# A change to a kernel

A Trainium2 kernel in Tile for eight cores. Each change is traced through the code before it is run; then its result is given, and at the end why.

## The inputs

From the reference program:

~~~python
kernel_name = 'mk_adaln_d1_jaxref_r8_3c0ce7'
~~~

The reference program's inputs, by name, type and shape, before any split over the cores:

~~~text
L0_attn_hidden_states: bfloat16 [1, 2048, 256]
L0_attn_in_proj_w: bfloat16 [1024, 256]
L0_attn_conv_w: bfloat16 [512, 1, 4]
L0_attn_conv_b: bfloat16 [512]
L0_attn_x_proj_w: bfloat16 [160, 512]
L0_attn_dt_proj_w: bfloat16 [512, 128]
L0_attn_dt_proj_b: bfloat16 [512]
L0_attn_A_log: bfloat16 [512, 16]
L0_attn_D: bfloat16 [512]
L0_attn_out_proj_w: bfloat16 [256, 512]
L0_ffn_gate_w: bfloat16 [64, 256]
L0_ffn_gu_w: bfloat16 [64, 128, 256]
L0_ffn_dp_w: bfloat16 [64, 256, 64]
L0_ffn_sh_gate_w: bfloat16 [64, 256]
L0_ffn_sh_up_w: bfloat16 [64, 256]
L0_ffn_sh_down_w: bfloat16 [256, 64]
L0_ffn_sh_gate1_w: bfloat16 [1, 256]
L0_c: bfloat16 [1, 256]
L0_wmod: bfloat16 [256, 1536]
~~~

## The kernel

This version passes the check below.

~~~python
import concourse.bass as bass
from concourse import mybir
from contextlib import ExitStack
F = mybir.ActivationFunctionType
A = mybir.AluOpType
AX = mybir.AxisListType
f32 = mybir.dt.float32
bf = mybir.dt.bfloat16
hf = mybir.dt.float16
NCH = 4
CH = 512
YS = 1024.0
LA = 8
PLAN = {18.5: [0], 19: [0], 19.5: [0], 20: [0], 20.5: [0], 21: [0], 22: [0], 22.5: [0], 23: [0], 23.5: [0], 24: [0], 24.5: [0],
        25: [0], 25.5: [0], 26: [0], 26.5: [0], 27: [0], 27.5: [0], 28: [0], 29: [0], 30: [0], 30.5: [1], 31: [0], 31.5: [1], 32: [0, 1], 32.5: [1]}
TAIL = [0, 0, 0, 0, 0, 0] + [1] * 12 + [2, 1] * 6
def input_shard_spec():
    X = ("core_a", "core_b", "hbm")
    return {
        "L0_ffn_gu_w": (X, None, None),
        "L0_ffn_dp_w": (X, None, None),
        "L0_attn_A_log": (X, None),
        "L0_attn_D": (X,),
    }
def kernel(tc, ins, outs):
    nc = tc.nc
    out = outs[0]
    v, s, g_, pe = nc.vector, nc.scalar, nc.gpsimd, nc.tensor
    x_in = ins["L0_attn_hidden_states"]
    pid = nc.partition_id()
    with ExitStack() as st:
        cst = st.enter_context(tc.sbuf_pool(name="cst", bufs=1))
        dram = st.enter_context(tc.tile_pool(name="dram", bufs=1, space=bass.MemoryType.DRAM))
        sp = st.enter_context(tc.sbuf_pool(name="sc", bufs=3))
        ap_ = st.enter_context(tc.sbuf_pool(name="ap", bufs=LA + 1))
        bp = st.enter_context(tc.sbuf_pool(name="bp", bufs=4))
        hp = st.enter_context(tc.sbuf_pool(name="hp", bufs=10))
        dtep = st.enter_context(tc.sbuf_pool(name="dtep", bufs=2))
        fw = st.enter_context(tc.sbuf_pool(name="fw", bufs=1))
        frx = ExitStack()
        fr = frx.enter_context(tc.sbuf_pool(name="fr", bufs=1))
        def T(shape, dt, name):
            return cst.tile(shape, dt, name=name)
        def FT(shape, dt, name):
            return fr.tile(shape, dt, name=name)
        wgu = [T([128, 8, 2, 512], bf, "wgu%d" % p) for p in range(2)]
        wdn = T([128, 8, 4, 256], bf, "wdn")
        dt_r = T([64, 8, 256], hf, "dt_r")
        us_r = T([64, 8, 256], hf, "us_r")
        sg_r = T([64, 8, 256], hf, "sg_r")
        Bb = T([128, 8, 256], hf, "Bb")
        Cb = T([128, 8, 256], hf, "Cb")
        y_r = [T([64, 8, 64], hf, "y_r%d" % c) for c in range(NCH)]
        NB = [128, 64, 64]
        o_r = [dram.tile([NB[b], 8, 256], bf, name="o_r%d" % b) for b in range(3)]
        sh_outs = [w[:] for w in wgu] + [wdn[:], dt_r[:], us_r[:], sg_r[:], Bb[:], Cb[:]] + [y[:] for y in y_r] + [o[:] for o in o_r]
        st.enter_context(tc.manual_schedule())
        xt = FT([128, 2, 256], bf, "xt")
        nc.sync.dma_start(out=xt[:], in_=x_in[0, bass.ds(pid * 256, 256), :].rearrange("(i p) h -> p i h", p=128))
        xh = FT([4, 256], bf, "xh")
        nc.sync.dma_start(out=xh[:], in_=x_in[0, bass.ds((pid * 256 + 2044) % 2048, 4), :])
        c_t = FT([128, 2], bf, "c_t")
        nc.scalar.dma_start(out=c_t[:], in_=ins["L0_c"][:, :].rearrange("o (k p) -> p (o k)", p=128))
        wmod = FT([128, 2, 1536], bf, "wmod")
        wmv = ins["L0_wmod"][:, :].rearrange("(k p) m -> p k m", p=128)
        nc.scalar.dma_start(out=wmod[:, :, 0:512], in_=wmv[:, :, 0:512])
        ipw = FT([128, 2, 4, 256], bf, "ipw")
        nc.sync.dma_start(out=ipw[:], in_=ins["L0_attn_in_proj_w"][:, :].rearrange("(t p m) h -> p t m h", t=2, m=4))
        xw = ins["L0_attn_x_proj_w"]
        xpw = FT([128, 512], bf, "xpw")
        nc.sync.dma_start(out=xpw[:], in_=xw[0:128, :])
        xpb = FT([32, 512], bf, "xpb")
        nc.sync.dma_start(out=xpb[:], in_=xw[128:160, :])
        dpw = FT([128, 4, 128], bf, "dpw")
        nc.sync.dma_start(out=dpw[:], in_=ins["L0_attn_dt_proj_w"][:, :].rearrange("(p m) r -> p m r", m=4))
        nc.sync.dma_start(out=wmod[:, :, 512:1536], in_=wmv[:, :, 512:1536])
        gun = fw.tile([128, 4, 2, 256], bf, name="gun")
        guv = ins["L0_ffn_gu_w"][:, :, :].rearrange("(p e) (t i) h -> t e i p h", e=2, t=2)
        for t in range(2):
            for e in range(2):
                nc.sync.dma_start(out=gun[64 * e:64 * e + 64, :, t, :], in_=guv[t, e])
        dpn = fw.tile([128, 2, 8, 64], bf, name="dpn")
        for m in range(2):
            nc.sync.dma_start(out=dpn[:, m], in_=ins["L0_ffn_dp_w"][:, 128 * m:128 * m + 128, :].rearrange("e p i -> p e i"))
        opw = fw.tile([128, 2, 512], bf, name="opw")
        nc.sync.dma_start(out=opw[:], in_=ins["L0_attn_out_proj_w"][:, :].rearrange("(m p) c -> p m c", p=128))
        xb = T([128, 3, 256], bf, "xb")
        xv = x_in[0, :, :].rearrange("(c r j) f -> r j c f", c=4, r=8)
        for h in range(2):
            nc.sync.dma_start(out=xb[64 * h:64 * h + 64, 0:1, :], in_=xv[bass.ds(pid, 1), :, h:h + 1, :].squeeze(0))
            nc.sync.dma_start(out=xb[64 * h:64 * h + 64, 1:3, :], in_=xv[bass.ds(pid, 1), :, 2:4, :].squeeze(0))
        idf = T([128, 128], f32, "idf")
        g_.memset(idf[:], 0.0)
        mhalf = T([128, 4], f32, "mhalf")
        g_.memset(mhalf[:], -0.5)
        g_.affine_select(out=idf[:], in_=idf[:], compare_op=A.not_equal, fill=1.0, base=0, pattern=[[-1, 128]], channel_multiplier=1)
        cw = FT([128, 4, 4], bf, "cw")
        g_.dma_start(out=cw[:], in_=ins["L0_attn_conv_w"][:, 0, :].rearrange("(p m) k -> p m k", m=4))
        wz = FT([128, 512], bf, "wz")
        v.memset(wz[:], 0.0)
        dum = FT([128, 1], f32, "dum")
        s.activation(dum[:], mhalf[:, 0:1], F.Silu)
        idb = T([128, 128], bf, "idb")
        v.tensor_copy(idb[:], idf[:])
        idh = T([128, 128], hf, "idh")
        v.tensor_copy(idh[:], idf[:])
        cbr = FT([128, 2, 4], bf, "cbr")
        g_.dma_start(out=cbr[:, 0, :], in_=ins["L0_attn_conv_b"][:].rearrange("(p m) -> p m", m=4))
        g_.dma_start(out=cbr[:, 1, :], in_=ins["L0_attn_dt_proj_b"][:].rearrange("(p m) -> p m", m=4))
        selbc = FT([32, 256], bf, "selbc")
        g_.tensor_copy(selbc[:].rearrange("k (q d n) -> k q d n", q=2, d=8),
                       idb[0:32, 0:32].rearrange("k (q n) -> k q n", q=2).unsqueeze(2).broadcast_to([32, 2, 8, 16]))
        msk = T([128, 8], f32, "msk")
        g_.memset(msk[:, 0:1], 0.0)
        g_.memset(msk[:, 1:8], 1.0)
        mv = FT([128, 3, 2], f32, "mv")
        g_.memset(mv[:], 1.0)
        on1 = T([64, 1], hf, "on1")
        g_.memset(on1[:], 1.0)
        cbf = FT([128, 2, 4], f32, "cbf")
        g_.tensor_copy(cbf[:], cbr[:])
        zr = T([128, 120], bf, "zr")
        g_.memset(zr[:], 0.0)
        al = FT([64, 16], bf, "al")
        g_.dma_start(out=al[:], in_=ins["L0_attn_A_log"][:, :])
        cc = st.enter_context(tc.collective(replica_groups=[list(range(8))], shared_outs=sh_outs, sems=16))
        sems = list(cc.sems)
        def xch(dst, src, **kw):
            sm = sems.pop(0)
            inc = cc.remote_dma_broadcast_einops(dst, src, remote_sem=sm, **kw)
            cc.wait_inc(sm, inc, acquire=[dst])
        PAT = "R (S a) b c -> S (a b) R c"
        AG = "R p f -> S p R f"
        fps = ExitStack()
        pp = fps.enter_context(tc.psum_pool(name="ps0", bufs=1))
        ppt = fps.enter_context(tc.psum_pool(name="pst", bufs=2))
        ppf = fps.enter_context(tc.psum_pool(name="psf", bufs=4))
        def trans(srcs, idn=idb):
            p = ppt.tile([128, 1024], bf, name="ptr")
            o = 0
            for a, M, K in srcs:
                pe.transpose(p[0:M, o:o + K], a, idn[0:K, 0:K])
                o += K
            return p
        def fp():
            return ppf.tile([128, 512], f32, name="pf")
        pw0 = fp()
        def warm(n):
            for i in range(n):
                pe.matmul(pw0[:], wz[:, 0:128], wz[:], start=True, stop=True)
        warm(16)
        st6 = FT([128, 3, 6], f32, "st6")
        for i in range(2):
            v.bn_stats(st6[:, i, :], xt[:, i, :])
        v.bn_stats(st6[0:4, 2, :], xh[:])
        for i in range(2):
            v.bn_aggr(mv[:, i, :], st6[:, i, :])
        v.bn_aggr(mv[0:4, 2, :], st6[0:4, 2, :])
        scf = FT([128, 2], f32, "scf")
        s.activation(scf[:], c_t[:], F.Silu)
        sc3 = FT([128, 2, 3], bf, "sc3")
        r1 = FT([128, 2], f32, "r1")
        r2 = FT([128, 2], f32, "r2")
        ve = FT([128, 3], f32, "ve")
        v.tensor_copy(sc3[:, :, 0], scf[:])
        v.tensor_scalar(ve[:], mv[:, :, 1], 1e-5, None, A.add)
        rs = FT([128, 3], f32, "rs")
        g_.tensor_tensor(rs[:], ve[:], mhalf[:, 0:3], A.pow)
        v.tensor_tensor(r1[:], scf[:], sc3[:, :, 0], A.subtract)
        v.tensor_copy(sc3[:, :, 1], r1[:])
        v.tensor_tensor(r2[:], r1[:], sc3[:, :, 1], A.subtract)
        v.tensor_copy(sc3[:, :, 2], r2[:])
        cdg = FT([128, 4, 4, 128], bf, "cdg")
        g_.affine_select(out=cdg[:].rearrange("p m k c -> p (m k) c"), in_=cw[:].rearrange("p m k -> p (m k)").unsqueeze(2).broadcast_to([128, 16, 128]),
                         compare_op=A.is_equal, fill=0.0, base=0, pattern=[[0, 16], [-1, 128]], channel_multiplier=1)
        sel = T([64, 1024], hf, "sel")
        g_.affine_select(out=sel[:].rearrange("k (m n) -> k m n", n=16), in_=on1[:].unsqueeze(2).broadcast_to([64, 64, 16]),
                         compare_op=A.is_equal, fill=0.0, base=0, pattern=[[-1, 64], [0, 16]], channel_multiplier=1)
        dD = FT([64, 1], bf, "dD")
        g_.dma_start(out=dD[:], in_=ins["L0_attn_D"][:].unsqueeze(1))
        gwn = fw.tile([65, 256], bf, name="gwn")
        g_.dma_start(out=gwn[0:64, :], in_=ins["L0_ffn_gate_w"][:, :])
        g_.dma_start(out=gwn[64:65, :], in_=ins["L0_ffn_sh_gate1_w"][:, :])
        shn = fw.tile([128, 256], bf, name="shn")
        g_.dma_start(out=shn[0:64, :], in_=ins["L0_ffn_sh_gate_w"][:, :])
        g_.dma_start(out=shn[64:128, :], in_=ins["L0_ffn_sh_up_w"][:, :])
        sdn = fw.tile([128, 2, 64], bf, name="sdn")
        g_.dma_start(out=sdn[:], in_=ins["L0_ffn_sh_down_w"][:, :].rearrange("(m p) i -> p m i", p=128))
        mod = T([128, 6, 2], f32, "mod")
        modf = mod[:].rearrange("p a b -> p (a b)")
        def mods(lo, hi):
            pm = pp.tile([128, 8, 3], f32, name="pm")
            for m in range(lo, hi):
                for k in range(2):
                    pe.matmul(pm[:, m - lo, :], wmod[:, k, 128 * m:128 * m + 128], sc3[:, k, :], start=(k == 0), stop=(k == 1))
            v.tensor_reduce(modf[:, lo:hi], pm[:, 0:hi - lo, :], axis=AX.X, op=A.add)
        ipT = FT([128, 2, 2, 512], bf, "ipT")
        pi = [trans([(ipw[:, t, m, 128 * k:128 * k + 128], 128, 128) for k in range(2) for m in range(4)]) for t in range(2)]
        s.copy(ipT[:, 0].rearrange("p k m -> p (k m)"), pi[0][:])
        xn = FT([128, 2, 256], hf, "xn")
        xnh = FT([4, 256], hf, "xnh")
        for i in range(2):
            v.tensor_scalar(xn[:, i, :], xt[:, i, :], mv[:, i, 0:1], rs[:, i:i + 1], A.subtract, A.mult)
        mods(0, 4)
        ca1 = FT([128, 2], f32, "ca1")
        v.tensor_scalar(ca1[:], mod[:, 1, :], 1.0, None, A.add)
        v.tensor_scalar(xnh[:], xh[:], mv[0:4, 2, 0:1], rs[0:4, 2:3], A.subtract, A.mult)
        pT = pp.tile([128, 2, 264], hf, name="pT")
        hT = FT([128, 2, 260], hf, "hT")
        for k in range(2):
            for i in range(2):
                pe.transpose(pT[:, k, 4 + 128 * i:132 + 128 * i], xn[:, i, 128 * k:128 * k + 128], idh[:])
        for k in range(2):
            pe.transpose(pT[:, k, 260:264], xnh[:, 128 * k:128 * k + 128], idh[0:4, 0:4])
        for k in range(2):
            v.tensor_scalar(hT[:, k, 4:260], pT[:, k, 4:260], ca1[:, k:k + 1], mod[:, 0, k:k + 1], A.mult, A.add)
        hh = FT([128, 2, 4], f32, "hh")
        for k in range(2):
            v.tensor_scalar(hh[:, k, :], pT[:, k, 260:264], ca1[:, k:k + 1], mod[:, 0, k:k + 1], A.mult, A.add)
        v.tensor_scalar(hT[:, :, 0:4], hh[:], msk[:, bass.ds(pid, 1)], None, A.mult)
        s.copy(ipT[:, 1].rearrange("p k m -> p (k m)"), pi[1][:])
        xpv = xpw[:].rearrange("r (p m) -> r m p", m=4)
        xbv = xpb[:].rearrange("r (p m) -> r m p", m=4)
        xpT = FT([128, 4, 128], bf, "xpT")
        xbT = FT([128, 4, 256], bf, "xbT")
        dtT = FT([128, 512], bf, "dtT")
        px_ = trans([(xpv[:, m, :], 128, 128) for m in range(4)] + [(dpw[:, m, :], 128, 128) for m in range(4)])
        warm(2)
        uu = FT([128, 4, 260], hf, "uu")
        for m in range(4):
            p = fp()
            for k in range(2):
                pe.matmul(p[:, 0:256], ipT[:, 0, k, 128 * m:128 * m + 128], hT[:, k, 4:260], start=(k == 0), stop=(k == 1))
            for k in range(2):
                pe.matmul(p[:, 256:260], ipT[:, 0, k, 128 * m:128 * m + 128], hT[:, k, 0:4], start=(k == 0), stop=(k == 1))
            if m % 2:
                s.copy(uu[:, m, 4:260], p[:, 0:256])
                s.copy(uu[:, m, 0:4], p[:, 256:260])
            else:
                v.tensor_copy(uu[:, m, 4:260], p[:, 0:256])
                v.tensor_copy(uu[:, m, 0:4], p[:, 256:260])
        v.tensor_copy(xpT[:].rearrange("p a b -> p (a b)"), px_[:, 0:512])
        v.tensor_copy(dtT[:], px_[:, 512:1024])
        pbs = []
        for h in range(2):
            pb = fp()
            for m in (2 * h, 2 * h + 1):
                pe.matmul(pb[:, 256 * (m % 2):256 * (m % 2) + 256], xbv[:, m, :], selbc[:], start=True, stop=True)
            v.tensor_copy(xbT[:, 2 * h:2 * h + 2, :].rearrange("p a b -> p (a b)"), pb[:])
        us = FT([128, 4, 256], hf, "us")
        sg = FT([128, 4, 256], hf, "sg")
        dt = FT([128, 4, 256], hf, "dt")
        for h in range(2):
            p = fp()
            for mm in range(2):
                m = 2 * h + mm
                for k in range(2):
                    pe.matmul(p[:, 256 * mm:256 * mm + 256], ipT[:, 1, k, 128 * m:128 * m + 128], hT[:, k, 4:260], start=(k == 0), stop=(k == 1))
            s.activation(sg[:, 2 * h:2 * h + 2, :].rearrange("p m t -> p (m t)"), p[:], F.Silu)
        for m in range(4):
            p = fp()
            for k in range(4):
                pe.matmul(p[:, 0:256], cdg[:, m, k, :], uu[:, m, k + 1:k + 257], start=(k == 0), stop=(k == 3))
            s.activation(us[:, m, :], p[:, 0:256], F.Silu, bias=cbf[:, 0, m:m + 1])
        xch(us_r[:], us[:], rearrange=PAT)
        px = fp()
        for k in range(4):
            pe.matmul(px[:, 0:256], xpT[:, k, :], us[:, k, :], start=(k == 0), stop=(k == 3))
        dtr = FT([128, 256], hf, "dtr")
        v.tensor_copy(dtr[:], px[:, 0:256])
        pbc = fp()
        Bl = FT([128, 256], hf, "Bl")
        Cl = FT([128, 256], hf, "Cl")
        for q in range(2):
            for k in range(4):
                pe.matmul(pbc[:, 256 * q:256 * q + 256], xbT[:, k, 128 * q:128 * q + 128], us[:, k, :], start=(k == 0), stop=(k == 3))
        for m in range(4):
            p = fp()
            pe.matmul(p[:, 0:256], dtT[:, 128 * m:128 * m + 128], dtr[:], start=True, stop=True)
            s.activation(dt[:, m, :], p[:, 0:256], F.Softplus, bias=cbf[:, 1, m:m + 1])
        v.tensor_scalar(Bl[:], pbc[:, 0:256], 1.0 / 32.0, None, A.mult)
        xch(Bb[:], Bl[:], repeat=AG)
        xch(dt_r[:], dt[:], rearrange=PAT)
        v.tensor_scalar(Cl[:], pbc[:, 256:512], 1.0 / 32.0, None, A.mult)
        xch(Cb[:], Cl[:], repeat=AG)
        xch(sg_r[:], sg[:], rearrange=PAT)
        r0 = FT([128, 8], f32, "r0")
        v.tensor_reduce(r0[:], idf[:].rearrange("p (d n) -> p d n", n=16), axis=AX.X, op=A.add)
        v.tensor_copy(zr[:, 56:64], r0[:])
        mn = FT([128, 16], f32, "mn")
        v.tensor_reduce(mn[:], idf[:].rearrange("p (d n) -> p n d", n=16), axis=AX.X, op=A.add)
        stk = T([128, 64], f32, "stk")
        v.tensor_tensor(stk[:], idf[:, 0:64], idf[:, 64:128], A.add)
        alh = FT([64, 16], hf, "alh")
        v.tensor_copy(alh[:], al[:])
        pA = pp.tile([128, 8, 16], f32, name="pm")
        for g in range(8):
            pe.matmul(pA[:, g, :], sel[:, 128 * g:128 * g + 128], alh[:], start=True, stop=True)
        am = FT([128, 8, 16], f32, "am")
        v.tensor_tensor(am[:], pA[:], mn[:].unsqueeze(1).broadcast_to([128, 8, 16]), A.mult)
        alc = FT([128, 8], f32, "alc")
        v.tensor_reduce(alc[:], am[:], axis=AX.X, op=A.add)
        ae = FT([128, 8], f32, "ae")
        s.activation(ae[:], alc[:], F.Exp)
        Acol = T([128, 8], f32, "Acol")
        v.tensor_scalar(Acol[:], ae[:], -1.0, None, A.mult)
        dDf = FT([64, 1], f32, "dDf")
        v.tensor_copy(dDf[:], dD[:])
        dgD = T([64, 64], bf, "dgD")
        v.tensor_scalar(dgD[:], idb[0:64, 0:64], dDf[:], 1.0 / YS, A.mult, A.mult)
        ogu = [T([128, 2, 512], bf, "ogu%d" % h) for h in range(2)]
        for h in range(2):
            p = trans([(gun[:, 2 * h + p_, t, 128 * k:128 * k + 128], 128, 128) for p_ in range(2) for t in range(2) for k in range(2)])
            (s.copy if h else v.tensor_copy)(ogu[h][:].rearrange("p a b -> p (a b)"), p[:])
        mods(4, 12)
        cb1 = T([128, 2], f32, "cb1")
        v.tensor_scalar(cb1[:], mod[:, 4, :], 1.0, None, A.add)
        gab = []
        for i, q in enumerate((2, 5)):
            t1 = FT([128, 2], f32, "gt1%d" % i)
            t2 = FT([128, 2], f32, "gt2%d" % i)
            gg = T([128, 2], f32, "gg%d" % i)
            v.scalar_tensor_tensor(t1[:], mod[:, q, :], -1.0, mod[:, q, :], A.mult, A.max)
            v.tensor_scalar(t2[:], mod[:, q, :], 0.0, 2.0, A.is_ge, A.mult)
            v.tensor_scalar(t1[:], t1[:], 0.25, None, A.max)
            v.scalar_tensor_tensor(gg[:], t2[:], -1.0, t1[:], A.add, A.mult)
            gab.append(gg)
        ga, gb = gab
        fps.close()
        Bf = Bb[:].rearrange("p r t -> p (r t)")
        Cf = Cb[:].rearrange("p r t -> p (r t)")
        dtf = dt_r[:].rearrange("p r t -> p (r t)")
        usf = us_r[:].rearrange("p r t -> p (r t)")
        sgf = sg_r[:].rearrange("p r t -> p (r t)")
        frx.close()
        sx = ExitStack()
        mo = st.enter_context(tc.sbuf_pool(name="mo", bufs=1))
        mo2 = st.enter_context(tc.sbuf_pool(name="mo2", bufs=2))
        ppm = st.enter_context(tc.psum_pool(name="psm", bufs=1))
        ppg = st.enter_context(tc.psum_pool(name="psg", bufs=3))
        ppd = st.enter_context(tc.psum_pool(name="psd", bufs=2))
        ppy = st.enter_context(tc.psum_pool(name="psy", bufs=1))
        dtu_r = cst.tile([64, 2048], hf, name="dtu_r")
        dte, aq, bq, hq, py = {}, {}, {}, {}, {}
        def mul_dtu(t0, t1):
            v.tensor_tensor(dtu_r[:, t0:t1], dtf[:, t0:t1], usf[:, t0:t1], A.mult)
        def load_dte(c):
            t0 = c * CH
            t = dtep.tile([128, 8, CH], hf, name="dte")
            for g in range(8):
                nc.sync.dma_start(out=t[:, g, :], in_=dtu_r[8 * g:8 * g + 8, t0:t0 + CH].unsqueeze(1).broadcast_to([8, 16, CH]))
            dte[c] = t
        def exp_u(i):
            c, g = divmod(i, 8)
            pd = ppd.tile([128, CH], f32, name="pd")
            pe.matmul(pd[:], sel[:, 128 * g:128 * g + 128], dtf[:, c * CH:(c + 1) * CH], start=True, stop=True)
            aq[i] = ap_.tile([128, CH], f32, name="a")
            s.activation(aq[i][:], pd[:], F.Exp, scale=Acol[:, g:g + 1])
        def b_u(i):
            c, g = divmod(i, 8)
            bq[i] = bp.tile([128, CH], hf, name="b")
            g_.tensor_tensor(bq[i][:], dte[c][:, g, :], Bf[:, c * CH:(c + 1) * CH], A.mult)
        def sc_u(i):
            c, g = divmod(i, 8)
            t0, t1 = c * CH, (c + 1) * CH
            hq[i] = hp.tile([128, CH], hf, name="h")
            v.tensor_tensor_scan(hq[i][:], aq.pop(i)[:], bq.pop(i)[:], 0.0 if c == 0 else hq[i - 8][:, CH - 1:CH], A.mult, A.add)
        def c_u(i):
            c, g = divmod(i, 8)
            t0, t1 = c * CH, (c + 1) * CH
            if g == 0:
                py[c] = ppy.tile([64, CH], f32, name="py")
                pe.matmul(py[c][:], dgD[:], usf[:, t0:t1], start=True, stop=False)
            hc = sp.tile([128, CH], hf, name="hc")
            v.tensor_tensor(hc[:], hq[i][:], Cf[:, t0:t1], A.mult)
            pe.matmul(py[c][:], zr[:, 56 - 8 * g:120 - 8 * g], hc[:], start=False, stop=(g == 7))
        def y_u(c):
            yg = mo2.tile([64, CH], hf, name="yg")
            v.tensor_tensor(yg[:], py[c][:], sgf[:, c * CH:(c + 1) * CH], A.mult)
            xch(y_r[c][:], yg[:], rearrange="R p (S j) -> S p R j")
        def trans2(srcs):
            p = ppg.tile([128, 1024], bf, name="pg")
            o = 0
            for a, M, K in srcs:
                pe.transpose(p[0:M, o:o + K], a, idb[0:K, 0:K])
                o += K
            return p
        odn = T([128, 4, 256], bf, "odn")
        woT = T([64, 8, 256], bf, "woT")
        gwT = T([128, 2, 65], f32, "gwT")
        shT = T([128, 2, 128], bf, "shT")
        sdT = T([64, 256], bf, "sdT")
        def prep():
            dpg = fw.tile([128, 2, 512], bf, name="dpg")
            for m in range(2):
                v.tensor_scalar(dpg[:, m, :], dpn[:, m].rearrange("p e i -> p (e i)"), gb[:, m:m + 1], None, A.mult)
            yield
            p = trans2([(dpg[:, m, 128 * p_:128 * p_ + 128], 128, 128) for p_ in range(4) for m in range(2)])
            s.copy(odn[:].rearrange("p a b -> p (a b)"), p[:])
            yield
            og = fw.tile([128, 2, 512], bf, name="og")
            for m in range(2):
                v.tensor_scalar(og[:, m, :], opw[:, m, :], ga[:, m:m + 1], None, A.mult)
            yield
            for h in range(2):
                yield
                p = trans2([(og[:, m, 64 * R:64 * R + 64], 64, 128) for R in range(4 * h, 4 * h + 4) for m in range(2)])
                s.copy(woT[:, 4 * h:4 * h + 4, :].rearrange("p r h -> p (r h)"), p[0:64, :])
            yield
            p = ppg.tile([128, 1024], bf, name="pg")
            for k in range(2):
                pe.transpose(p[:, 66 * k:66 * k + 65], gwn[:, 128 * k:128 * k + 128], idb[0:65, 0:65])
                pe.transpose(p[:, 256 + 128 * k:384 + 128 * k], shn[:, 128 * k:128 * k + 128], idb[:])
            for k in range(2):
                s.copy(gwT[:, k, :], p[:, 66 * k:66 * k + 65])
            s.copy(shT[:].rearrange("p k m -> p (k m)"), p[:, 256:512])
            yield
            sdg = fw.tile([128, 2, 64], bf, name="sdg")
            for m in range(2):
                v.tensor_scalar(sdg[:, m, :], sdn[:, m, :], gb[:, m:m + 1], None, A.mult)
            p = trans2([(sdg[:, m, :], 64, 128) for m in range(2)])
            s.copy(sdT[:], p[0:64, 0:256])
            yield
        def back(b, silu):
            big = b == 0
            po = ppm.tile([128, 256], f32, name="po")
            for R in range(8):
                for h in range(2):
                    pe.matmul(po[64 * h:64 * h + 64, :], y_r[h if big else b + 1][:, R, :], woT[:, R, :], start=(R == 0), stop=(R == 7))
            x1 = mo2.tile([128, 256], f32, name="x1")
            v.scalar_tensor_tensor(x1[:], po[:], YS, xb[:, b, :], A.mult, A.add)
            yield
            s6 = mo.tile([128, 6], f32, name="s6")
            v.bn_stats(s6[:], x1[:])
            yield
            m2 = mo.tile([128, 2], f32, name="m2")
            v.bn_aggr(m2[:], s6[:])
            yield
            ve = mo.tile([128, 1], f32, name="ve2")
            v.tensor_scalar(ve[:], m2[:, 1:2], 1e-5, None, A.add)
            r = mo.tile([128, 1], f32, name="r2_")
            g_.tensor_tensor(r[:], ve[:], mhalf[:, 0:1], A.pow)
            yield
            xn2 = mo.tile([128, 256], f32, name="xn2")
            v.tensor_scalar(xn2[:], x1[:], m2[:, 0:1], r[:], A.subtract, A.mult)
            pt = ppm.tile([128, 2, 128], f32, name="po")
            for k in range(2):
                pe.transpose(pt[:, k, :], xn2[:, 128 * k:128 * k + 128], idf[:])
            h2f = mo.tile([128, 2, 128], f32, name="h2f")
            h2 = mo2.tile([128, 2, 128], hf, name="h2")
            for k in range(2):
                s.activation(h2f[:, k, :], pt[:, k, :], F.Identity, bias=mod[:, 3, k:k + 1], scale=cb1[:, k:k + 1])
            g_.tensor_copy(h2[:], h2f[:])
            yield
            pl = ppm.tile([128, 65], f32, name="po")
            for k in range(2):
                pe.matmul(pl[:], h2f[:, k, :], gwT[:, k, :], start=(k == 0), stop=(k == 1))
            m8 = mo.tile([128, 8], f32, name="m8")
            v.max(m8[:], pl[:, 0:64])
            yield
            nm = mo.tile([128, 1], f32, name="nm")
            v.tensor_scalar(nm[:], m8[:, 0:1], -1.0, None, A.mult)
            rp = mo.tile([128, 64], f32, name="rp")
            v.match_replace(rp[:], m8[:], pl[:, 0:64], -3.0e38)
            yield
            mk = mo.tile([128, 64], f32, name="mk")
            v.tensor_tensor(mk[:], rp[:], pl[:, 0:64], A.not_equal)
            th = mo.tile([128, 1], f32, name="th")
            s.activation(th[:], pl[:, 64:65], F.Tanh, scale=0.5)
            ex = mo.tile([128, 64], f32, name="ex")
            s.activation(ex[:], pl[:, 0:64], F.Exp, bias=nm[:])
            yield
            em = mo.tile([128, 64], f32, name="em")
            sm = mo.tile([128, 1], f32, name="sm")
            v.scalar_tensor_tensor(em[:], ex[:], 1.0, mk[:], A.mult, A.mult, accum_out=sm[:])
            yield
            ri = mo.tile([128, 1], f32, name="ri")
            v.reciprocal(ri[:], sm[:])
            wsc = 1.0 if silu else 0.5
            sgt = mo2.tile([128, 1], f32, name="sgt")
            v.tensor_scalar(sgt[:], th[:], 1.0, 0.5 * wsc, A.add, A.mult)
            yield
            W2 = mo2.tile([128, 4, 8, 2], hf, name="W2")
            if big:
                v.tensor_scalar(W2[:], em[:].rearrange("t (r p e) -> t p r e", p=4, e=2), ri[:], wsc, A.mult, A.mult)
            else:
                for h in range(2):
                    hs = slice(64 * h, 64 * h + 64)
                    v.tensor_scalar(W2[hs, :, 0:4, :], em[hs, 32 * h:32 * h + 32].rearrange("t (r p e) -> t p r e", p=4, e=2), ri[hs, :], wsc, A.mult, A.mult)
            yield
            nq = 8 if big else 4
            def gu(q, t):
                pg = ppg.tile([128, 512], f32, name="pg")
                p_, r0_ = (q // 2, 4 * (q % 2)) if big else (q, 0)
                for k in range(2):
                    o = 256 * t + 128 * k
                    if big:
                        pe.matmul(pg[:], h2[:, k, :], wgu[p_ // 2][:, r0_:r0_ + 4, p_ % 2, o:o + 128], start=(k == 0), stop=(k == 1))
                    else:
                        for h in range(2):
                            pe.matmul(pg[64 * h:64 * h + 64, :], h2[:, k, 64 * h:64 * h + 64], wgu[p_ // 2][:, 4 * h:4 * h + 4, p_ % 2, o:o + 128], start=(k == 0), stop=(k == 1))
                return pg
            psh = ppm.tile([128, 128], f32, name="po")
            for k in range(2):
                pe.matmul(psh[:], h2[:, k, :], shT[:, k, :], start=(k == 0), stop=(k == 1))
            S = mo.tile([128, 8, 512], hf, name="S")
            ssh = mo.tile([128, 64], hf, name="ssh")
            if silu:
                s.activation(ssh[:], psh[:, 0:64], F.Silu)
            else:
                s.activation(ssh[:], psh[:, 0:64], F.Tanh, scale=0.5)
            ush = mo.tile([128, 64], hf, name="ush")
            s.copy(ush[:], psh[:, 64:128])
            if not silu:
                gsh = mo.tile([128, 64], hf, name="gsh")
                v.scalar_tensor_tensor(gsh[:], ssh[:], 1.0, psh[:, 0:64], A.add, A.mult)
                ssh = gsh
            tsh = mo.tile([128, 64], bf, name="tsh")
            if silu:
                for q in range(nq):
                    pg = gu(q, 0)
                    s.activation(S[:, q, :], pg[:], F.Silu)
                    if q % 2:
                        yield "silu"
            v.scalar_tensor_tensor(tsh[:], ush[:], sgt[:], ssh[:], A.mult, A.mult)
            pst = ppm.tile([64, 128], bf, name="po")
            pe.transpose(pst[:], tsh[:], idb[:])
            tshT = mo.tile([64, 128], bf, name="tshT")
            s.copy(tshT[:], pst[:])
            pout = ppm.tile([128, 256], f32, name="pout")
            pe.matmul(pout[0:128 if big else 64, :], tshT[:, 0:128 if big else 64], sdT[:], start=True, stop=False)
            yield
            pend = []
            def down(q, tT):
                p_, r0_ = (q // 2, 4 * (q % 2)) if big else (q, 0)
                for r_ in range(4):
                    if big:
                        pe.matmul(pout[:], tT[:, r_, :], wdn[:, r0_ + r_, p_, :], start=False, stop=(q == nq - 1 and r_ == 3))
                    else:
                        for h in range(2):
                            pe.matmul(pout[64 * h:64 * h + 64, :], tT[:, r_, 64 * h:64 * h + 64], wdn[:, 4 * h + r_, p_, :],
                                      start=(h == 1 and q == 0 and r_ == 0), stop=(q == nq - 1 and r_ == 3))
            def mid(q, sw, u16):
                t2 = mo2.tile([128, 512], bf, name="t2")
                v.tensor_tensor(t2[:], sw[:], u16[:], A.mult)
                pt2 = ppg.tile([128, 4, 128], bf, name="pg")
                for r_ in range(4):
                    pe.transpose(pt2[:, r_, :], t2[:, 128 * r_:128 * r_ + 128], idb[:])
                tT = mo2.tile([128, 4, 128], bf, name="tT")
                (v.tensor_copy if not silu or q % 2 else s.copy)(tT[:], pt2[:])
                return tT
            m_, d_ = None, None
            for q in range(nq + 2):
                if q < nq:
                    if silu:
                        sq = S[:, q, :]
                    else:
                        pg = gu(q, 0)
                        tq = mo2.tile([128, 512], hf, name="tq")
                        s.activation(tq[:], pg[:], F.Tanh, scale=0.5)
                        s_ = mo2.tile([128, 512], hf, name="s_")
                        v.scalar_tensor_tensor(s_[:], tq[:], 1.0, pg[:], A.add, A.mult)
                        sq = s_[:]
                    pu = gu(q, 1)
                    u16 = mo2.tile([128, 512], hf, name="u16")
                    s.copy(u16[:], pu[:])
                    Wq = (W2[:, q // 2, 4 * (q % 2):4 * (q % 2) + 4, :] if big else W2[:, q, 0:4, :]).rearrange("p r e -> p (r e)")
                    sw = mo2.tile([128, 512], hf, name="sw")
                    g_.tensor_tensor(sw[:].rearrange("p (e i) -> p e i", i=64), sq.rearrange("p (e i) -> p e i", i=64),
                                     Wq.unsqueeze(2).broadcast_to([128, 8, 64]), A.mult)
                nd = None
                if m_ is not None:
                    nd = (m_[0], mid(*m_))
                if d_ is not None:
                    down(*d_)
                d_ = nd
                m_ = (q, sw, u16) if q < nq else None
                yield
            ob = mo2.tile([128, 256], bf, name="ob")
            if big:
                v.tensor_tensor(ob[:], pout[:], x1[:], A.add)
                src = ob[:]
            else:
                of = mo.tile([128, 256], f32, name="of")
                v.scalar_tensor_tensor(of[:], x1[:], 0.5, pout[:], A.mult, A.add)
                pf = ppm.tile([64, 256], f32, name="po")
                pe.matmul(pf[:], stk[:], of[:], start=True, stop=True)
                v.tensor_copy(ob[0:64, :], pf[:])
                src = ob[0:64, :]
            xch(o_r[b][:], src, repeat=AG)
            if big:
                for h in range(2):
                    nc.sync.dma_start(out=out[0, 512 * h:512 * h + 512, :].rearrange("(r j) f -> j r f", r=8), in_=o_r[b][64 * h:64 * h + 64])
            else:
                nc.sync.dma_start(out=out[0, 512 + 512 * b:1024 + 512 * b, :].rearrange("(r j) f -> j r f", r=8), in_=o_r[b][:])
        mul_dtu(0, CH)
        load_dte(0)
        mul_dtu(CH, 4 * CH)
        load_dte(1)
        ne = nb = 0
        gens = {}
        hold = False
        pg_ = prep()
        def step(b):
            if b not in gens:
                gens[b] = back(b, b == 0)
            return next(gens[b], None) == "silu"
        for i in range(33):
            while ne < min(32, i + LA) and not hold:
                exp_u(ne)
                ne += 1
            while nb < min(32, i + 2):
                b_u(nb)
                nb += 1
            if i < 32:
                sc_u(i)
            for b in PLAN.get(i, ()):
                hold = step(b)
            if i:
                c_u(i - 1)
                if i % 8 == 0:
                    y_u(i // 8 - 1)
            if i == 1:
                xch(wgu[0][:].rearrange("p r a b -> p r (a b)"), ogu[0][:].rearrange("p a b -> p (a b)"), repeat=AG)
            elif i == 3:
                xch(wgu[1][:].rearrange("p r a b -> p r (a b)"), ogu[1][:].rearrange("p a b -> p (a b)"), repeat=AG)
            elif i == 9:
                xch(wdn[:].rearrange("p r a b -> p r (a b)"), odn[:].rearrange("p a b -> p (a b)"), repeat=AG)
            if 1 <= i < 9:
                next(pg_, None)
            if i in (8, 16):
                load_dte(i // 8 + 1)
            for b in PLAN.get(i + 0.5, ()):
                hold = step(b)
        for b in TAIL:
            step(b)
        for b in range(3):
            for _ in gens[b]:
                pass
~~~

## The check

Each version is built for the chip and then run in the instruction-level simulator with its race detector on. The run must end, and the outputs must be finite and agree with the reference within bounds. A version can fail by a data race, a semaphore race, a deadlock, NaN or inf, wrong values, a read of memory that it has not written, or a refusal by the build. The simulator fills memory that was never written with NaN and refuses most reads of bytes that still belong to an earlier tile. Tile gives a tile its slot at its first write; tiles of one tag take their slots in the order in which the code first writes them, while other ready work may be reordered; a deadlock over slots is found when the kernel is built. The race detector takes semaphore waits and drains, with what follows from them, as order. Queue order serves between TensorE's matmuls and transposes, except in the row-tile case below; on another engine it does not order a compute instruction's write after an earlier compute instruction's read, whatever the distance. It also counts as data races, when nothing orders them, two engines on one PSUM bank and 32-partition quadrant, reads included; two matmuls from different row tiles of one tiling mode into one bank and quadrant; and two Pool instructions in which different Q7 cores both read or both write the same 16 partitions, the cores being counted from each operand's start partition. A wait on an engine's compute instruction covers its earlier compute instructions. Most reads of SBUF or PSUM bytes last written under another tensor's name are refused, padding included.

## Change 1, to the kernel above

~~~diff
--- before.py
+++ after.py
@@ -11,9 +11,8 @@
 CH = 512
 YS = 1024.0
 LA = 8
-PLAN = {18.5: [0], 19: [0], 19.5: [0], 20: [0], 20.5: [0], 21: [0], 22: [0], 22.5: [0], 23: [0], 23.5: [0], 24: [0], 24.5: [0],
-        25: [0], 25.5: [0], 26: [0], 26.5: [0], 27: [0], 27.5: [0], 28: [0], 29: [0], 30: [0], 30.5: [1], 31: [0], 31.5: [1], 32: [0, 1], 32.5: [1]}
-TAIL = [0, 0, 0, 0, 0, 0] + [1] * 12 + [2, 1] * 6
+PLAN = {19: [0], 19.5: [0], 20: [0], 20.5: [0], 21: [0], 21.5: [0], 22: [0], 22.5: [0], 23: [0], 23.5: [0], 24: [0], 24.5: [0], 25: [0], 25.5: [0], 26: [0], 26.5: [0], 27: [0], 27.5: [0], 28: [0], 28.5: [0], 29: [0], 29.5: [0], 30: [0], 30.5: [0], 31: [0], 31.5: [0], 32: [0], 32.5: [0]}
+TAIL = [0, 0, 1, 0, 1, 0, 1, 0, 1, 0, 1] + [1] * 7 + [2, 1] * 7
 def input_shard_spec():
     X = ("core_a", "core_b", "hbm")
     return {
@@ -117,12 +116,6 @@
         g_.memset(mv[:], 1.0)
         on1 = T([64, 1], hf, "on1")
         g_.memset(on1[:], 1.0)
-        cbf = FT([128, 2, 4], f32, "cbf")
-        g_.tensor_copy(cbf[:], cbr[:])
-        zr = T([128, 120], bf, "zr")
-        g_.memset(zr[:], 0.0)
-        al = FT([64, 16], bf, "al")
-        g_.dma_start(out=al[:], in_=ins["L0_attn_A_log"][:, :])
         cc = st.enter_context(tc.collective(replica_groups=[list(range(8))], shared_outs=sh_outs, sems=16))
         sems = list(cc.sems)
         def xch(dst, src, **kw):
@@ -176,6 +169,12 @@
         sel = T([64, 1024], hf, "sel")
         g_.affine_select(out=sel[:].rearrange("k (m n) -> k m n", n=16), in_=on1[:].unsqueeze(2).broadcast_to([64, 64, 16]),
                          compare_op=A.is_equal, fill=0.0, base=0, pattern=[[-1, 64], [0, 16]], channel_multiplier=1)
+        cbf = FT([128, 2, 4], f32, "cbf")
+        g_.tensor_copy(cbf[:], cbr[:])
+        zr = T([128, 120], bf, "zr")
+        g_.memset(zr[:], 0.0)
+        al = FT([64, 16], bf, "al")
+        g_.dma_start(out=al[:], in_=ins["L0_attn_A_log"][:, :])
         dD = FT([64, 1], bf, "dD")
         g_.dma_start(out=dD[:], in_=ins["L0_attn_D"][:].unsqueeze(1))
         gwn = fw.tile([65, 256], bf, name="gwn")
@@ -195,8 +194,8 @@
                     pe.matmul(pm[:, m - lo, :], wmod[:, k, 128 * m:128 * m + 128], sc3[:, k, :], start=(k == 0), stop=(k == 1))
             v.tensor_reduce(modf[:, lo:hi], pm[:, 0:hi - lo, :], axis=AX.X, op=A.add)
         ipT = FT([128, 2, 2, 512], bf, "ipT")
-        pi = [trans([(ipw[:, t, m, 128 * k:128 * k + 128], 128, 128) for k in range(2) for m in range(4)]) for t in range(2)]
-        s.copy(ipT[:, 0].rearrange("p k m -> p (k m)"), pi[0][:])
+        pi = lambda ts: [trans([(ipw[:, t, m, 128 * k:128 * k + 128], 128, 128) for k in range(2) for m in range(4)]) for t in ts]
+        s.copy(ipT[:, 0].rearrange("p k m -> p (k m)"), pi([0])[0][:])
         xn = FT([128, 2, 256], hf, "xn")
         xnh = FT([4, 256], hf, "xnh")
         for i in range(2):
@@ -218,14 +217,17 @@
         for k in range(2):
             v.tensor_scalar(hh[:, k, :], pT[:, k, 260:264], ca1[:, k:k + 1], mod[:, 0, k:k + 1], A.mult, A.add)
         v.tensor_scalar(hT[:, :, 0:4], hh[:], msk[:, bass.ds(pid, 1)], None, A.mult)
-        s.copy(ipT[:, 1].rearrange("p k m -> p (k m)"), pi[1][:])
         xpv = xpw[:].rearrange("r (p m) -> r m p", m=4)
         xbv = xpb[:].rearrange("r (p m) -> r m p", m=4)
         xpT = FT([128, 4, 128], bf, "xpT")
         xbT = FT([128, 4, 256], bf, "xbT")
         dtT = FT([128, 512], bf, "dtT")
+        for h in range(2):
+            pb = fp()
+            for m in (2 * h, 2 * h + 1):
+                pe.matmul(pb[:, 256 * (m % 2):256 * (m % 2) + 256], xbv[:, m, :], selbc[:], start=True, stop=True)
+            s.copy(xbT[:, 2 * h:2 * h + 2, :].rearrange("p a b -> p (a b)"), pb[:])
         px_ = trans([(xpv[:, m, :], 128, 128) for m in range(4)] + [(dpw[:, m, :], 128, 128) for m in range(4)])
-        warm(2)
         uu = FT([128, 4, 260], hf, "uu")
         for m in range(4):
             p = fp()
@@ -241,22 +243,9 @@
                 v.tensor_copy(uu[:, m, 0:4], p[:, 256:260])
         v.tensor_copy(xpT[:].rearrange("p a b -> p (a b)"), px_[:, 0:512])
         v.tensor_copy(dtT[:], px_[:, 512:1024])
-        pbs = []
-        for h in range(2):
-            pb = fp()
-            for m in (2 * h, 2 * h + 1):
-                pe.matmul(pb[:, 256 * (m % 2):256 * (m % 2) + 256], xbv[:, m, :], selbc[:], start=True, stop=True)
-            v.tensor_copy(xbT[:, 2 * h:2 * h + 2, :].rearrange("p a b -> p (a b)"), pb[:])
         us = FT([128, 4, 256], hf, "us")
         sg = FT([128, 4, 256], hf, "sg")
         dt = FT([128, 4, 256], hf, "dt")
-        for h in range(2):
-            p = fp()
-            for mm in range(2):
-                m = 2 * h + mm
-                for k in range(2):
-                    pe.matmul(p[:, 256 * mm:256 * mm + 256], ipT[:, 1, k, 128 * m:128 * m + 128], hT[:, k, 4:260], start=(k == 0), stop=(k == 1))
-            s.activation(sg[:, 2 * h:2 * h + 2, :].rearrange("p m t -> p (m t)"), p[:], F.Silu)
         for m in range(4):
             p = fp()
             for k in range(4):
@@ -283,7 +272,6 @@
         xch(dt_r[:], dt[:], rearrange=PAT)
         v.tensor_scalar(Cl[:], pbc[:, 256:512], 1.0 / 32.0, None, A.mult)
         xch(Cb[:], Cl[:], repeat=AG)
-        xch(sg_r[:], sg[:], rearrange=PAT)
         r0 = FT([128, 8], f32, "r0")
         v.tensor_reduce(r0[:], idf[:].rearrange("p (d n) -> p d n", n=16), axis=AX.X, op=A.add)
         v.tensor_copy(zr[:, 56:64], r0[:])
@@ -304,6 +292,17 @@
         s.activation(ae[:], alc[:], F.Exp)
         Acol = T([128, 8], f32, "Acol")
         v.tensor_scalar(Acol[:], ae[:], -1.0, None, A.mult)
+        s.copy(ipT[:, 1].rearrange("p k m -> p (k m)"), pi([1])[0][:])
+        for h in range(2):
+            p = fp()
+            for mm in range(2):
+                m = 2 * h + mm
+                for k in range(2):
+                    pe.matmul(p[:, 256 * mm:256 * mm + 256], ipT[:, 1, k, 128 * m:128 * m + 128], hT[:, k, 4:260], start=(k == 0), stop=(k == 1))
+            th = FT([128, 512], hf, "sgt%d" % h)
+            s.activation(th[:], p[:], F.Tanh, scale=0.5)
+            v.scalar_tensor_tensor(sg[:, 2 * h:2 * h + 2, :].rearrange("p m t -> p (m t)"), th[:], 1.0, p[:], A.add, A.mult)
+        xch(sg_r[:], sg[:], rearrange=PAT)
         dDf = FT([64, 1], f32, "dDf")
         v.tensor_copy(dDf[:], dD[:])
         dgD = T([64, 64], bf, "dgD")
@@ -347,7 +346,7 @@
         def load_dte(c):
             t0 = c * CH
             t = dtep.tile([128, 8, CH], hf, name="dte")
-            for g in range(8):
+            for g in range(2 if c == 0 else 0, 8):
                 nc.sync.dma_start(out=t[:, g, :], in_=dtu_r[8 * g:8 * g + 8, t0:t0 + CH].unsqueeze(1).broadcast_to([8, 16, CH]))
             dte[c] = t
         def exp_u(i):
@@ -359,6 +358,11 @@
         def b_u(i):
             c, g = divmod(i, 8)
             bq[i] = bp.tile([128, CH], hf, name="b")
+            if i < 2:
+                pu = ppg.tile([128, CH], f32, name="pg")
+                pe.matmul(pu[:], sel[:, 128 * g:128 * g + 128], dtu_r[:, 0:CH], start=True, stop=True)
+                v.tensor_tensor(bq[i][:], pu[:], Bf[:, 0:CH], A.mult)
+                return
             g_.tensor_tensor(bq[i][:], dte[c][:, g, :], Bf[:, c * CH:(c + 1) * CH], A.mult)
         def sc_u(i):
             c, g = divmod(i, 8)
@@ -428,7 +432,7 @@
                 for h in range(2):
                     pe.matmul(po[64 * h:64 * h + 64, :], y_r[h if big else b + 1][:, R, :], woT[:, R, :], start=(R == 0), stop=(R == 7))
             x1 = mo2.tile([128, 256], f32, name="x1")
-            v.scalar_tensor_tensor(x1[:], po[:], YS, xb[:, b, :], A.mult, A.add)
+            v.scalar_tensor_tensor(x1[:], po[:], YS * 0.5, xb[:, b, :], A.mult, A.add)
             yield
             s6 = mo.tile([128, 6], f32, name="s6")
             v.bn_stats(s6[:], x1[:])
@@ -605,11 +609,15 @@
             if b not in gens:
                 gens[b] = back(b, b == 0)
             return next(gens[b], None) == "silu"
+        b_u(0)
+        exp_u(0)
+        exp_u(1)
+        ne, nb = 2, 1
         for i in range(33):
             while ne < min(32, i + LA) and not hold:
                 exp_u(ne)
                 ne += 1
-            while nb < min(32, i + 2):
+            while nb < min(32, i + 2 + (i > 0)):
                 b_u(nb)
                 nb += 1
             if i < 32:
@@ -620,11 +628,11 @@
                 c_u(i - 1)
                 if i % 8 == 0:
                     y_u(i // 8 - 1)
-            if i == 1:
+            if i == 4:
                 xch(wgu[0][:].rearrange("p r a b -> p r (a b)"), ogu[0][:].rearrange("p a b -> p (a b)"), repeat=AG)
-            elif i == 3:
+            elif i == 6:
                 xch(wgu[1][:].rearrange("p r a b -> p r (a b)"), ogu[1][:].rearrange("p a b -> p (a b)"), repeat=AG)
-            elif i == 9:
+            elif i == 12:
                 xch(wdn[:].rearrange("p r a b -> p r (a b)"), odn[:].rearrange("p a b -> p (a b)"), repeat=AG)
             if 1 <= i < 9:
                 next(pg_, None)
~~~

### Trace

1. The diff, hunk by hunk.
 - `PLAN`/`TAIL`: the interleaving of the `back(b)` generators, hence the order on pools `mo`, `mo2`, `psm` (tags `po`, `pout`, one slot each) and `psg`.
 - `cbf`, `zr`, `al` move later on the Pool queue.
 - `pi` becomes a lambda; half 1 is transposed later (tag `ptr`, two slots).
 - The `xbT` block moves up and evacuates with `s.copy`; `warm(2)` goes (tag `pf`, four slots).
 - `sg` moves down and becomes tanh plus a Vector op with new tiles `sgt0`, `sgt1`; `xch(sg_r)` follows it.
 - `load_dte(0)` skips g=0,1; `b_u(0)`, `b_u(1)` go through PE and `psg`.
 - `YS * 0.5` in `x1`.
 - The main loop: preamble `b_u(0)`, two `exp_u`, deeper `b` lookahead, later weight sends.

2. Pool moves. Do readers still come later? `cbf` is first read by the `us` activation, `zr[:, 56:64]` is overwritten by `v.tensor_copy(zr[:, 56:64], r0[:])`, and `al` is read by `v.tensor_copy(alh[:], al[:])`. All are written later in the code than the new positions. The moved compute operands all start at partition 0, so the same Q7 core serves the same partitions in both neighbours. Closed.

3. `pf` and `ptr` tiles. The order is now `pw0`, two `pb`, four `uu` tiles, four conv tiles, `px`, `pbc`, four `dt` tiles, two `sg` tiles. If the fourth `dt` tile takes the slot of `pbc`, PE waits for the `Bl` and `Cl` reads. Those are Vector reads that need only `pbc`, not a `dt` tile, so no cycle arises. `ptr` runs pi0, `px_`, pi1, two `ogu`; each has its copy before the tile two later. `xbv` and `selbc` are written before their matmuls, and ScalarE may read PSUM into SBUF. Closed.

4. `sg` value. `th = tanh(x/2)`, then `(th + 1) * p`, which is 2·silu(x). `sg_r` feeds only `yg`, `yg` only `y_r`, and `y_r` only the `po` matmuls, where `YS * 0.5` takes the factor back. The Vector op has one PSUM input, `p`, and one SBUF input, `th`; the PSUM page of the Trainium skill allows at most one tensor input from PSUM. The ScalarE and VectorE reads of this bank are ordered through `th`. The new tiles are 1024 bytes each. A sum over the printed pools is near 205,300 bytes with `fr` open, against about 212,992 usable by the SBUF page. Closed.

5. Collective semaphores. Sends pop in the order us, Bb, dt, Cb, sg, wgu0 (i=4), wgu1 (i=6), y0 (i=8), wdn (i=12), y1, y2, o0, y3, o1, o2: 15 of 16. `odn` is ready from `prep` by i=2, and `wgu` is first read in step 12 of `back(0)`. Closed.

6. The `b` path. `b_u(0)` and `b_u(1)` read `dtu_r[:, 0:CH]`, written by `mul_dtu(0, CH)`, through a `pg` tile of one bank. The Vector multiply has `pu` in PSUM and `Bf` in SBUF. No reader of `dte[0][:, 0:2]` remains, since `b_u` returns early for i<2.
 Trips: i=0 issues b1; i=1 issues b2, b3; i=2 issues b4, needing the slot of b0, consumed by `sc_u(0)`; in the middle, i=8 issues b10, needing b6, scanned at i=6. The last is b31 at i=29. `load_dte(2)` at i=8 replaces `dte[0]`, last read by b7 at i=5; `load_dte(3)` at i=16 replaces `dte[1]`, last read by b15 at i=13. Closed.

7. `hold` and `back(0)`. Its resumptions: 1 `x1`, 2 stats, 3 aggr, 4 `r`, 5 `h2`, 6 `m8`, 7 `rp`, 8 `ex`, 9 `em`, 10 `sgt`, 11 `W2`, 12–15 silu, 16 `pout` start, 17–26 ten loop trips, 27 the end. `PLAN` has 28 entries from 19 to 32.5, so step n falls at 19+(n−1)/2: silu begins at 24.5, the end is at 32. At i=24, `ne` is already 32, so `hold` starves no scan. `y_r[0]` and `y_r[1]` are sent at i=8 and 16. The zeros in `TAIL` are then no-ops on an exhausted generator.

8. `back(1)` against `back(2)`. The small form has resumptions 1–11 as above, 12 (`pout` start), 13–18 (six trips, `nq + 2` with nq=4), and 19 (`of`, `pf`, `ob`, send). `TAIL` gives b1 five steps, then `[1] * 7`, so 12. Then `[2, 1] * 7` pairs b2 step k with b1 step 12+k, and the last pair is b2 step 7 followed by b1 step 19.
 Which tag-`po` tile is live there? b2 step 6 writes `pl = ppm.tile([128, 65], f32, name="po")` and reads it with `v.max`. Step 7 reads it in `v.match_replace`. Step 8 still reads it three times: `v.tensor_tensor(mk[:], rp[:], pl[:, 0:64], A.not_equal)`, and `s.activation` into `th` and `ex`.
 b1 step 19, before that step 8, allocates `pf = ppm.tile([64, 256], f32, name="po")`. `psm` has `bufs=1`, so `pf` needs the slot that `pl` holds.

9. Does that close into a cycle? The `pf` matmul waits for `pl` to be released, which needs `mk`, `th` and `ex`. On the Vector queue b1 step 19 writes `of`, then `v.tensor_copy(ob[0:64, :], pf[:])`, which waits for the `pf` matmul. `mk` of b2 step 8 stands behind that copy. So copy → `pf` matmul → release of `pl` → `mk` → behind the copy. VectorE's queue is strict FIFO by the Trainium skill's PSUM page, so in code order the cycle cannot resolve.
 The escape would be moving `mk` ahead of the copy, since `mk` is otherwise ready. The kernel enters `tc.manual_schedule()`, whose body is not printed; its name points to code order being kept.

10. Did the old lists have the same shape? Old `PLAN` gave b1 four steps and `TAIL` twelve, so 16. Then the pairs are (2:1, 1:17), (2:2, 1:18), (2:3, 1:19). At b1 step 19, b2 stood after step 3, with its only `po` tile already read by `x1` in step 1. No live `po` then, so the hazard is new.

11. Other overlaps in the tail. `pout` of b0 is read at i=32 before b1 writes its own. `x1` and `h2` of b2 take the slots of b0. The one-slot `mo` tiles of b1 used by b2 steps 1–7 are finished by b1 step 8. These close.

12. Weighing: every dataflow and numeric change closes, and only the `po` slot in the last `TAIL` pair does not. Kept in code order, `pf` and the readers of `pl` wait on each other on every run, and the slot deadlock should be found at build. The doubt is whether the schedule may hoist b2 step 8. Forecast: deadlock.

Verdict before the run: it deadlocks (chance of passing: 17 in 100).

### Result

The version deadlocked.

~~~text
concourse.bass_interp.DeadlockException: Deadlock detected!
Tile po_1595 (needed by I-1596, InstMatmult from kernel.py::591) is waiting for a slot of tag 'po' (without tag= or offset=, a tile's tag is its name) of pool 'psm' (bufs=1); all of that tag's slots are held by po_1575.
If the tiles on a line above must be live at the same time, raise bufs= for their tag or give some of them another tag.
Core 0, ins I-1597, InstTensorCopy from kernel.py::592 deadlocked waiting for instruction I-1596, InstMatmult from kernel.py::591 to complete in instruction I-1597
Core 0, ins I-1598, InstRemoteDMABroadcastHostgenTriggerAnt from kernel.py::123 deadlocked waiting for instruction I-1597, InstTensorCopy from kernel.py::592 to complete in instruction I-1598
Core 0, ins I-1599, InstRemoteWaitInc from kernel.py::124 deadlocked waiting for instruction I-1598, InstRemoteDMABroadcastHostgenTriggerAnt from kernel.py::123 to complete in instruction I-1599
Core 0, ins I-1600, InstDMACopy from kernel.py::599 deadlocked waiting for instruction I-1599, InstRemoteWaitInc from kernel.py::124 to complete in instruction I-1600
Core 0, ins I-1600, InstDMACopy from kernel.py::599 deadlocked waiting for instruction I-1598, InstRemoteDMABroadcastHostgenTriggerAnt from kernel.py::123 to complete in instruction I-1600
Core 0, ins I-1602, InstTensorTensor from kernel.py::471 deadlocked waiting for instruction I-1597, InstTensorCopy from kernel.py::592 to start in instruction I-1602
Core 0, ins I-1604, InstActivation from kernel.py::473 deadlocked waiting for instruction I-1602, InstTensorTensor from kernel.py::471 to complete in instruction I-1604
Core 0, ins I-1606, InstActivation from kernel.py::475 deadlocked waiting for instruction I-1602, InstTensorTensor from kernel.py::471 to complete in instruction I-1606
Core 0, ins I-1606, InstActivation from kernel.py::475 deadlocked waiting for instruction I-1604, InstActivation from kernel.py::473 to start in instruction I-1606
[cut]
~~~

## Trying a fix

Steps 8 and 9 found it: po_1595 is `pf` of b1 step 19, likely po_1575 is `pl` of b2 step 6, I-1597 is the copy into `ob`, and I-1602, I-1604 and I-1606 are `mk`, `th` and `ex`. The repair puts b2 step 8 before b1 step 19.

~~~diff
--- before.py
+++ after.py
@@ -13,5 +13,5 @@
 LA = 8
 PLAN = {19: [0], 19.5: [0], 20: [0], 20.5: [0], 21: [0], 21.5: [0], 22: [0], 22.5: [0], 23: [0], 23.5: [0], 24: [0], 24.5: [0], 25: [0], 25.5: [0], 26: [0], 26.5: [0], 27: [0], 27.5: [0], 28: [0], 28.5: [0], 29: [0], 29.5: [0], 30: [0], 30.5: [0], 31: [0], 31.5: [0], 32: [0], 32.5: [0]}
-TAIL = [0, 0, 1, 0, 1, 0, 1, 0, 1, 0, 1] + [1] * 7 + [2, 1] * 7
+TAIL = [0, 0, 1, 0, 1, 0, 1, 0, 1, 0, 1] + [1] * 7 + [2, 1] * 6 + [2, 2, 1]
 def input_shard_spec():
     X = ("core_a", "core_b", "hbm")
~~~

After six pairs b1 stands at step 18 and b2 at 6. The last group runs b2 steps 7 and 8, then b1 step 19, so every reader of `pl` precedes the copy and `pf` gets a free slot. No tile is added; b2 step 8 reuses `mo` tiles that b1 left by step 10. The remaining doubt is a race or a value fault in the moved `sg` or `b` path that the deadlock hid. Chance of passing: 85 in 100.

The patched version passed the check.

The run confirms that moving b2 step 8 before b1 step 19 removes the deadlock and that no second fault was hidden behind it; the patched version was not run on a chip. The patch cures the fault. It gives up only the place of b1's last step, which now follows one more step of b2. By the code, `[1] * 9 + [2, 1] * 5` would also serve, untested.

## Why change 1 failed

A tile of a one-slot tag is first written only after the last use of the tile before it, so work that waits for the new tile must not stand, in an in-order queue, ahead of a remaining reader of the old one. The message states the slot rule, and the PSUM page of the Trainium skill calls VectorE's queue strict FIFO. In the original kernel generator 2 was only past step 3 at that point, with no live `po` tile.

On a chip. The build stops while the instructions are being ordered, so no program exists and nothing reaches a chip.

The trace in hindsight. The forecast was right, and by the true cause. Steps 8 and 9 decided it, and both hold.

Step 9 rested partly on `tc.manual_schedule()`, whose body is not printed, and step 12 left open whether step 8 of generator 2 might be hoisted. The message settles that: `mk` waits for the copy to start. The patched version, which differs only in the `TAIL` line, passes, so the closings in steps 2 to 7 and 11 stand in the simulator too.

To carry over. When a change alters how generators that share a one-slot tag are interleaved, list for each pair of steps which tile is live across a yield. Then check that nothing that waits for another generator's new tile of that tag stands, in any engine's queue, ahead of a remaining reader of the live tile or of work that such a reader needs.
